# Differential attention layer followed by a routed mixture-of-experts feed-forward

A Trainium2 kernel in raw Bass, and a series of changes to it. Each change is traced through the code, then its result is given.

The kernel runs three phases, `project`, `attend` and `experts`, each a block with one instruction stream per engine. `project` normalises the input, multiplies it by the weights in high and low halves, and stores the parts. `attend` walks `STEPS` steps through a ring of `RING` slots: the tensor engine fills score and maximum banks, the vector engine reduces the maxima, the scalar engine takes `Exp`, and the gpsimd engine cuts the masked triangles and mixes the results. `experts` loops over batches and over `NX` experts in each, and mixes and routes the next batch while the present one is computed. Within a block, order between engines, and between most dependent instructions of one engine, comes from counted semaphores, several of which start from an offset that stands for free buffers.

## The inputs

The reference program's inputs, by name, type and shape:

~~~text
L0_attn_x: float32 [4, 512, 256]
L0_attn_Wq: float32 [256, 256]
L0_attn_Wk: float32 [256, 256]
L0_attn_Wv: float32 [256, 256]
L0_attn_Wo: float32 [256, 256]
L0_attn_lq1: float32 [8]
L0_attn_lk1: float32 [8]
L0_attn_lq2: float32 [8]
L0_attn_lk2: float32 [8]
L0_ffn_router_weight: float32 [16, 256]
L0_ffn_e_bias: float32 [16]
L0_ffn_w_up: float32 [16, 256, 128]
L0_ffn_w_down: float32 [16, 128, 256]
L0_ffn_shared_up: float32 [256, 512]
L0_ffn_shared_down: float32 [512, 256]
~~~

## The kernel

This version passes the check below. Parts that the changes do not touch are left out, as marked.

~~~python
import math
from contextlib import ExitStack
from collections import namedtuple
import concourse.bass as bass
from concourse import mybir
F32 = mybir.dt.float32
F32R = mybir.dt.float32r
BF16 = mybir.dt.bfloat16
ALU = mybir.AluOpType
ACT = mybir.ActivationFunctionType
AX = mybir.AxisListType
P = 128
LAMBDA_INIT = 0.8 - 0.6 * math.exp(-0.3 * 12)
EPS = 1e-5
GROUPS = 4
MASKED = -2.0e38
FAR = -1.0e30
class Shapes:
    pass
class Tensors:
    pass
def named(found):
    return namedtuple("Named", sorted(found))(**found)
def allocator(nc, stack, where, block=""):
    def tensor(name, shape, dt=F32):
        where[name] = stack.enter_context(nc.sbuf_tensor(block + name, list(shape), dt))
    def banks(name, n):
        where[name] = [stack.enter_context(nc.psum_tensor(f"{block}{name}{i}", [P, 512], F32))
                                for i in range(n)]
    def sems(names):
        for name in names.split():
            where[name] = stack.enter_context(nc.semaphore(block + name))
    return tensor, banks, sems
def chained(eng, semaphore, base=0):
    count = [0]
    def link(ins):
        count[0] += 1
        ins.then_inc(semaphore, 1)
        eng.wait_ge(semaphore, base + count[0])
    link.count = count
    return link
def stand(eng, passed):
    eng.sem_inc(passed, 1)
def matmul3(pe, o, w, m, start=True, stop=True):
# ... lines 45 to 64 left out
PARTS_STORED = (4 * 2 + 1) * 16
STORED_EARLY = 2
# ... lines 67 to 78 left out
STEP_LOADS = 1 + 4
def project(nc, D, K, S):
    B, T, E, TB, KC, G, HD, VD, VW = D.B, D.T, D.E, D.TB, D.KC, D.G, D.HD, D.VD, D.VW
    made = {}
    with ExitStack() as st:
# ... lines 84 to 91 left out
        tensor("std", [P, TB])
        tensor("rstd", [P, TB])
        made["xT_h"], made["xT_l"] = K.ffn_h[:, 0:2 * KC, :], K.ffn_l[:, 0:2 * KC, :]
        tensor("table", [P, 1])
        tensor("lam_in", [P, 4, HD])
        tensor("lam_pr", [P, 2, HD])
        banks("ps_t", KC)
        banks("ps_qk", 4)
        banks("ps_v", 2)
        w_loaded = [st.enter_context(nc.semaphore(f"w_loaded{n}")) for n in range(4)]
        x_loaded = [st.enter_context(nc.semaphore(f"x_loaded{n}")) for n in range(TB + B - 1)]
        sems("passed lam_loaded eps_set ident_set ones_set masks_set rings_set w_high w_low table_in dve_step var_ready "
             "std_ready xn_ready xT_turned xTh_ready xTl_ready qk_done v_done ph_ready pl_ready "
             "v_copied")
        M = named(made)
        LN_STEPS = 2 * TB
        block = st.enter_context(nc.Block())
        @block.sync
        def _(sp):
            for b in range(B):
                for t in range(TB) if b == 0 else (None,):
                    tiles = slice(t, t + 1) if b == 0 else slice(b * TB, (b + 1) * TB)
                    sp.dma_start(M.x[:, tiles], S.x.rearrange("b (t p) e -> p (b t) e", p=P)[:, tiles]
                                 ).then_inc(x_loaded[t if b == 0 else TB - 1 + b], 16)
            def store(b):
                sp.wait_ge(M.ph_ready, 4 * b + 4)
                sp.wait_ge(M.pl_ready, 4 * b + 4 + 4)
                sp.wait_ge(M.v_copied, TB * b + TB + 4)
                store_parts(sp, D, K, S, b)
            store(0)
            sp.wait_ge(M.rings_set, 2)
            sp.wait_ge(K.parts_stored, PARTS_STORED)
            for j in range(D.RING):
                load_kq(sp, D, K, S, j, j)
                if j < D.RING - 1:
                    load_v(sp, K, S, j, j)
            for b in range(1, STORED_EARLY):
                store(b)
        @block.scalar
        def _(act):
# ... lines 132 to 135 left out
            def high(n):
                act.wait_ge(w_loaded[n], 16)
                act.copy(M.w_h[:, n] if n < 3 else K.wo_h[:, :, :], M.w_raw[:, n]).then_inc(M.w_high, 1)
            def spread(b):
                act.wait_ge(M.var_ready, b + 1)
                act.activation(M.std[:, :], M.mv[:, :, 1], ACT.Sqrt, bias=K.eps_col[:, 0:1]
                               ).then_inc(M.std_ready, 1)
# ... lines 143 to 147 left out
            def parts_high(b):
                for c in range(4):
                    act.wait_ge(M.qk_done, 4 * b + c + 1)
                    act.activation(entry(K.part_h, 4 * b + c), M.ps_qk[c][:, :], ACT.Copy,
                                   scale=D.SCALE if c < KC else 1.0).then_inc(M.ph_ready, 1)
            def values(b):
                act.wait_ge(M.v_done, b + 3)
                for t in range(TB):
                    act.copy(K.v_stage[:, bass.ds(b, 1), :, t, :, 0:VD].rearrange("p o g h d -> p (o g) h d"),
                             M.ps_v[t // 2][:, (t % 2) * E:(t % 2 + 1) * E].rearrange(
                                 "p (g h d) -> p g h d", g=G, d=VD)).then_inc(M.v_copied, 1)
            act.activation(M.table[:, :], K.eps_col[:, :], ACT.Sqrt).then_inc(M.table_in, 1)
            for n in range(3):
# ... lines 161 to 169 left out
                spread(b + 1)
                parts_high(b)
                turned_high(b + 1)
                values(b)
            parts_high(B - 1)
            values(B - 1)
        @block.gpsimd
        def _(pool):
            pool.sem_inc(M.v_copied, 4)
            pool.sem_inc(M.v_done, 2)
            pool.sem_inc(M.xT_turned, 1)
            pool.sem_inc(M.xTl_ready, KC)
            pool.sem_inc(M.pl_ready, 4)
# ... lines 183 to 188 left out
            def low(n):
                high_half = M.w_h[:, n] if n < 3 else K.wo_h[:, :, :]
                low_half = M.w_l[:, n] if n < 3 else K.wo_l[:, :, :]
                pool.wait_ge(M.w_high, n + 1)
                pool.tensor_tensor(low_half, M.w_raw[:, n], high_half.bitcast(F32),
                                   ALU.subtract).then_inc(M.w_low, 1)
            pool.memset(K.v_stage[:, :, :, :, :, :], 1.0).then_inc(M.ones_set, 1)
            for n in range(3):
# ... lines 197 to 211 left out
        def _(dve):
            def x_tile(b, t):
                return entry(M.x, b * TB + t)
            def norm(b):
# ... lines 216 to 228 left out
                for t in range(TB):
                    dve.tensor_scalar(M.xn[:, t, :], x_tile(b, t), M.mv[:, t, 0:1],
                                      M.rstd[:, t:t + 1], ALU.subtract, ALU.mult).then_inc(M.xn_ready, 1)
            def turned_low(b):
                for c in range(KC):
                    dve.wait_ge(M.xTh_ready, KC * b + c + 1)
                    at = KC * (b % 2) + c
                    dve.tensor_tensor(entry(M.xT_l, at), M.ps_t[c][:, :], entry(M.xT_h, at).bitcast(F32),
                                      ALU.subtract).then_inc(M.xTl_ready, 1)
            def parts_low(b):
                for c in range(4):
                    dve.wait_ge(M.ph_ready, 4 * b + c + 1)
                    dve.scalar_tensor_tensor(entry(K.part_l, 4 * b + c), M.ps_qk[c][:, :],
                                             D.SCALE if c < KC else 1.0,
                                             entry(K.part_h, 4 * b + c).bitcast(F32), ALU.mult,
                                             ALU.subtract).then_inc(M.pl_ready, 1)
            norm(0)
            for b in range(1, B):
# ... lines 247 to 251 left out
                turned_low(b + 1)
            parts_low(B - 1)
            link = chained(dve, M.dve_step, LN_STEPS * B)
            dve.wait_ge(M.lam_loaded, 64)
            pairs = M.lam_in[:, :, :].rearrange("p (a two) d -> p a two d", two=2)
            link(dve.tensor_tensor(M.lam_pr[:, :, :], pairs[:, :, 0, :], pairs[:, :, 1, :], ALU.mult))
            dve.tensor_reduce(K.lam_sum[:, :], M.lam_pr[:, :, :], AX.X, ALU.add).then_inc(K.lam_dot, 1)
        @block.tensor
        def _(pe):
            pe.wait_ge(M.ident_set, 2)
            def turn(b):
                pe.wait_ge(M.xTl_ready, KC * b + KC)
                for t in range(TB):
# ... lines 265 to 282 left out
            def values(b, j):
                pe.wait_ge(M.w_low, 3)
                pe.wait_ge(M.v_copied, 4 * b + 4)
                for t in range(TB):
                    for c in range(KC):
                        ins = matmul3(pe, M.ps_v[t // 2][:, (t % 2) * E:(t % 2 + 1) * E],
                                      [x[:, KC * j + c, t * P:(t + 1) * P] for x in (M.xT_h, M.xT_l)],
                                      [w[:, 2, c, :] for w in (M.w_h, M.w_l)],
                                      start=c == 0, stop=c == KC - 1)
                ins.then_inc(M.v_done, 1)
# ... lines 293 to 302 left out
def mix_tensors(D, tensor):
    H = D.G * 2 * D.TB
# ... lines 305 to 315 left out
def rows_T(K, b, low, c):
    return K.q_ring[:, bass.ds(1 + b % 2, 1), 2 * low + c, :].rearrange("p o t -> p (o t)")
def tiles_of(D, halves):
    return [t for h in halves for t in range(h * D.TB // 2, (h + 1) * D.TB // 2)]
def square(pool, D, K, M, b, halves=(0, 1)):
    n = D.G // 2
    for h in halves:
# ... lines 323 to 325 left out
def head_spread(act, D, K, M, b):
    act.wait_ge(K.mean_ready, b + 1)
    act.activation(M.head_std[:, :], M.mean_sq[:, :], ACT.Sqrt, bias=K.eps_col[:, 0:1],
                   scale=1.0 / D.VD).then_inc(K.head_std_ready, 1)
def heads_high(act, D, K, M, b):
    act.wait_ge(K.heads_turned, b + 1)
    for c in range(D.KC):
        act.copy(heads_T(K, 0, c), M.ps_t[c][:, :]).then_inc(K.aTh_ready, 1)
def spread(act, D, K, M, b):
    act.wait_ge(K.var_ready, b + 1)
    act.activation(M.std[:, :], M.mv[:, :, 1], ACT.Sqrt, bias=K.eps_col[:, 0:1]
                   ).then_inc(K.std_ready, 1)
# ... lines 338 to 341 left out
def mean_square(dve, D, K, M, b):
    dve.wait_ge(K.squared, 2 * b + 2)
    dve.tensor_reduce(M.mean_sq[:, :], M.square[:, :, :], AX.X, ALU.add).then_inc(K.mean_ready, 1)
def head_scale(dve, D, K, M, b):
    link = chained(dve, K.dve_step, D.MIX_STEPS * b)
    dve.wait_ge(K.head_std_ready, b + 1)
    link(dve.reciprocal(M.head_rstd[:, :], M.head_std[:, :]))
    link(dve.tensor_scalar(M.head_rstd[:, :], M.head_rstd[:, :], 1.0 - LAMBDA_INIT, None, ALU.mult))
def norm_heads(dve, D, K, M, b, halves=(0, 1)):
    if 0 in halves:
        dve.wait_ge(K.rows_turned, b + 1)
    heads = entries(K.attn, b * D.G, D.G).rearrange("p g (t h d) -> p g t h d", t=D.TB, d=D.VD)
    scale = M.head_rstd[:, :].rearrange("p (g t h) -> p g t h", t=D.TB, h=2)
    for t in tiles_of(D, halves):
        dve.tensor_tensor(M.normed[:, t, :].rearrange("p (g h d) -> p g h d", g=D.G, d=D.VD),
                          heads[:, :, t], scale[:, :, t].unsqueeze(3).to_broadcast([P, D.G, 2, D.VD]),
                          ALU.mult).then_inc(K.heads_normed, 1)
def heads_low(dve, D, K, M, b, halves=(0, 1)):
    for c in halves:
        dve.wait_ge(K.aTh_ready, D.KC * b + c + 1)
        dve.tensor_tensor(heads_T(K, 1, c), M.ps_t[c][:, :], heads_T(K, 0, c).bitcast(F32),
                          ALU.subtract).then_inc(K.aTl_ready, 1)
def add_rows(dve, D, K, M, b, halves=(0, 1)):
    dve.wait_ge(K.x_loaded, 16 * b + 16)
    dve.wait_ge(K.projected, b + 1)
    for pair in halves:
        rows = entries(K.x_sb, b * D.TB + 2 * pair, 2).rearrange("p t e -> p (t e)")
        dve.tensor_tensor(rows, rows, M.ps_x[pair][:, :], ALU.add).then_inc(K.dve_step, 1)
def row_stats(dve, D, K, M, b, halves=(0, 1)):
    base = D.MIX_STEPS * b + 2
    if 0 in halves:
        dve.wait_ge(K.dve_step, base + 2)
        stand(dve, M.passed)
    for t in tiles_of(D, halves):
        dve.bn_stats(M.stats[:, t, :], entry(K.x_sb, b * D.TB + t)).then_inc(K.dve_step, 1)
    if 1 not in halves:
        return
    dve.wait_ge(K.dve_step, base + 2 + D.TB)
    stand(dve, M.passed)
    for t in range(D.TB):
        dve.bn_aggr(M.mv[:, t, :], M.stats[:, t, :]).then_inc(
            K.var_ready if t == D.TB - 1 else K.dve_step, 1)
def norm_rows(dve, D, K, M, b, halves=(0, 1)):
    if 0 in halves:
        dve.wait_ge(K.std_ready, b + 1)
        dve.reciprocal(M.rstd[:, :], M.std[:, :]).then_inc(K.dve_step, 1)
        dve.wait_ge(K.dve_step, D.MIX_STEPS * b + 4 + 2 * D.TB)
        dve.wait_ge(K.heads_turned, b + 1)
    for t in tiles_of(D, halves):
        dve.tensor_scalar(M.normed[:, t, :], entry(K.x_sb, b * D.TB + t), M.mv[:, t, 0:1],
                          M.rstd[:, t:t + 1], ALU.subtract, ALU.mult).then_inc(K.rows_normed, 1)
def rows_low(dve, D, K, M, b, halves=(0, 1)):
    for c in halves:
        dve.wait_ge(K.xTh_ready, D.KC * b + c + 1)
        dve.tensor_tensor(rows_T(K, b, 1, c), M.ps_t[c][:, :], rows_T(K, b, 0, c).bitcast(F32),
                          ALU.subtract).then_inc(K.xTl_ready, 1)
def turn_heads(pe, D, K, M, b):
    pe.wait_ge(K.heads_normed, D.TB * b + D.TB)
    pe.wait_ge(K.y_ready, 2 * b + 2)
    turn(pe, D, K, M, K.heads_turned)
def turn_rows(pe, D, K, M, b):
    pe.wait_ge(K.rows_normed, D.TB * b + D.TB)
    turn(pe, D, K, M, K.rows_turned)
def turn(pe, D, K, M, semaphore):
    for c in range(D.KC):
        for t in range(D.TB):
            ins = pe.transpose(M.ps_t[c][:, t * P:(t + 1) * P],
                               M.normed[:, t, c * P:(c + 1) * P], K.ident[:, :])
    ins.then_inc(semaphore, 1)
def project_heads(pe, D, K, M, b):
    pe.wait_ge(K.aTl_ready, D.KC * b + D.KC)
    pe.wait_ge(K.comb_copied, b + 1)
    for t in range(D.TB):
        for c in range(D.KC):
            ins = matmul3(pe, M.ps_x[t // 2][:, (t % 2) * D.E:(t % 2 + 1) * D.E],
                          [heads_T(K, low, c)[:, t * P:(t + 1) * P] for low in range(2)],
                          [w[:, c, :] for w in (K.wo_h, K.wo_l)],
                          start=c == 0, stop=c == D.KC - 1)
    ins.then_inc(K.projected, 1)
def attend(nc, D, K, S):
    T, TB, VD, VW, SH, ROWS, HD, STEPS = D.T, D.TB, D.VD, D.VW, D.SH, D.ROWS, D.HD, D.STEPS
    RING, E, KC, NS, NX = D.RING, D.E, D.KC, D.NS, D.NX
    ROUNDS = STEPS // RING
    made = {}
    with ExitStack() as st:
# ... lines 427 to 429 left out
        tensor("probs", [P, 5, 2, 512])
        tensor("pv_copy", [P, T])
        tensor("sums_pv", [P, 2, TB, SH, VW])
        tensor("recip", [P, 2, TB, 2, 2])
        tensor("first", [P, TB, 2, VD])
        tensor("second", [P, TB, 2, VD])
        tensor("lam_exp", [P, 2])
        tensor("neg_max", [P, TB, SH])
        tensor("neg_max2", [P, TB, 2, SH], F32R)
        made["ps_s"] = st.enter_context(nc.psum_tensor("ps_s", [P, 2, 2, 512], F32))
        banks("ps_m", 2)
        made["ps_t"] = made["ps_x"] = made["ps_m"]
        banks("ps_pv", 1)
        banks("ps_turn", 1)
        mix_tensors(D, tensor)
        weights_loaded = [st.enter_context(nc.semaphore(f"weights_loaded{j}")) for j in range(2)]
        m_loaded = [st.enter_context(nc.semaphore(f"m_loaded{j}")) for j in range(RING)]
        sems("passed lam_exped lam_step pv_zeroed s_filled exp_done max_filled max_read max_step max_halves m_turned "
             "m_copied weights_high weights_low cut_done pv_stage pv_copied out_turned acc_stored recip_step recip_ready parts_ready mixed")
        M = named(made)
        def chunk(u):
            if u < 2:
                return [(n, 2 * u + n, 0, 0) for n in range(2)]
            if u < 4:
                return [(n, 2 * (u - 2) + n, kb, col) for n in range(2) for kb, col in ((1, 0), (3, 384))]
            return [(s // 2, s, 2, 256 * (s % 2)) for s in range(SH)]
        CHUNKS = 5
        WEIGHT_ROUNDS = NX // RING
        FILLS = [(3, [s]) for s in range(SH)] + [(2, [s]) for s in range(SH)] + [(1, [0, 1]), (1, [2, 3])] \
            + [(0, list(range(SH)))]
        NF = len(FILLS)
        block = st.enter_context(nc.Block())
        @block.sync
        def _(sp):
# ... lines 464 to 482 left out
            def step(i, j, last=False, weights=True):
                if not (last and j > 0):
                    sp.wait_ge(M.pv_stage, 3 * i + 3)
                    load_v(sp, K, S, i + RING - 1, (j - 1) % RING)
                if not (last and j == RING - 1):
                    load_max(i + 1, (j + 1) % RING)
                if weights:
                    load_weights(i, j)
                if not last:
                    sp.wait_ge(M.s_filled, CHUNKS * i + CHUNKS)
                    load_kq(sp, D, K, S, i + RING, j)
            for j in range(RING):
# ... lines 495 to 511 left out
        def _(pool):
# ... lines 513 to 536 left out
            def step(i, j, first=False, weights=True):
                pool.wait_ge(M.exp_done, CHUNKS * i + 2 + 2)
                stand(pool, M.passed)
                cut(M.probs[:, 0:2].rearrange("p u n q -> p (u n) q")[:, :, 0:P])
                pool.wait_ge(M.exp_done, CHUNKS * i + 4 + 2)
                stand(pool, M.passed)
                tiles = M.probs[:, 2:4].rearrange("p u n q -> p (u n) q")
                cut(tiles[:, :, 0:P])
                cut(tiles[:, :, T - P:T])
                pool.wait_ge(M.exp_done, CHUNKS * i + 5 + 2)
                stand(pool, M.passed)
                halves = M.probs[:, 4].rearrange("p n (a q) -> p (n a) q", a=2)
                cut(halves[:, :, 0:P])
                if not first:
                    mix(i - 1, (j - 1) % RING)
                if weights:
                    split_low(i, j)
# ... lines 554 to 567 left out
        def _(act):
# ... lines 569 to 572 left out
            def exp(i, u, parity):
                act.wait_ge(M.s_filled, CHUNKS * i + u + 1)
                act.wait_ge(M.pv_stage, 3 * i + u // 2 + 1)
                act.activation(M.probs[:, u], M.ps_s[:, parity], ACT.Exp).then_inc(M.exp_done, 1)
            def copy_max(i, j):
                act.wait_ge(M.m_turned, i + 1)
                act.copy(M.m_rows[:, j % 2, :], M.ps_turn[0][0:2 * SH, :]).then_inc(M.m_copied, 1)
            def copy_pv(i):
# ... lines 581 to 583 left out
            def split_high(n, j):
                turn = n // 2 if isinstance(n, int) else r_turns[0] * (RING // 2) + j // 2
                act.wait_ge(weights_loaded[j % 2], 32 * (turn + 1))
                act.copy(entry(K.ffn_h, n), M.weights[:, j % 2, :]).then_inc(M.weights_high, 1)
            def step(i, j, first=False, last=False, weights=True):
                exp(i, 0, (CHUNKS * j) % 2)
                if not first:
                    copy_pv(i - 1)
                if not (last and j == RING - 1):
                    copy_max(i + 1, (j + 1) % RING)
                exp(i, 1, (CHUNKS * j + 1) % 2)
                for u in range(2, CHUNKS):
                    exp(i, u, (CHUNKS * j + u) % 2)
                    if last and j == 1 and u == 3:
                        head_spread(act, D, K, M, 0)
                    if last and j == 2 and u == 3:
                        heads_high(act, D, K, M, 0)
                if weights:
                    split_high(i, j)
                if last and j == 3:
                    spread(act, D, K, M, 0)
            act.wait_ge(K.lam_dot, 1)
            act.activation(M.lam_exp[:, :], K.lam_sum[:, :], ACT.Exp).then_inc(M.lam_exped, 1)
            r_turns = [0]
            copy_max(0, 0)
            for j in range(RING):
                step(j, j, first=j == 0)
            with act.Fori(1, WEIGHT_ROUNDS) as r:
                r_turns[0] = r
# ... lines 613 to 622 left out
        def _(dve):
# ... lines 624 to 626 left out
            def reduce(i, j, f, first=False):
                tile, heads = FILLS[f]
                if f == 0 and not first:
                    dve.wait_ge(M.max_halves, i)
                dve.wait_ge(M.max_filled, NF * i + f + 1)
                dve.tensor_reduce(M.neg_max[:, tile, heads[0]:heads[-1] + 1],
                                  M.ps_m[(NF * j + f) % 2][:, 0:len(heads) * (tile + 1) * P]
                                  .rearrange("p (s k) -> p s k", s=len(heads)),
                                  AX.X, ALU.max, negate=True).then_inc(M.max_read, 1)
            def halves(i, first=False):
                dve.wait_ge(M.max_read, NF * i + NF + 2)
                if not first:
                    dve.wait_ge(M.m_turned, i)
                dve.tensor_copy(M.neg_max2[:, :, 0, :], M.neg_max[:, :, :]).then_inc(M.max_step, 1)
                dve.wait_ge(M.max_step, i + 1)
                dve.tensor_tensor(M.neg_max2[:, :, 1, :], M.neg_max[:, :, :],
                                  M.neg_max2[:, :, 0, :].bitcast(F32), ALU.subtract
                                  ).then_inc(M.max_halves, 1)
            def store(i, j):
                dve.wait_ge(M.out_turned, i + 2)
# ... lines 647 to 654 left out
                               ).then_inc(M.recip_step, 1)
                dve.wait_ge(M.recip_step, i + 1)
                odd = r.rearrange("p t h two -> p (t h) two")[:, :, 1]
                dve.tensor_scalar(odd, odd, K.neg_lam[:, 0:1], None, ALU.mult).then_inc(M.recip_ready, 1)
            def step(i, j, first=False, last=False):
                ahead = not (last and j >= RING - 2)
                if last and j == 1:
                    mean_square(dve, D, K, M, 0)
                if last and j == 2:
                    head_scale(dve, D, K, M, 0)
                    norm_heads(dve, D, K, M, 0)
                for f in range(NF):
                    if ahead:
                        reduce(i + 2, (j + 2) % RING, f)
                    if f == 3 and not first:
                        store(i - 1, (j - 1) % RING)
                if ahead:
                    halves(i + 2)
                if last and j == 2:
                    heads_low(dve, D, K, M, 0)
                if last and j == 3:
                    add_rows(dve, D, K, M, 0)
                    row_stats(dve, D, K, M, 0)
                    norm_rows(dve, D, K, M, 0)
            for i in range(2):
                for f in range(NF):
                    reduce(i, i, f, first=i == 0)
                halves(i, first=i == 0)
            link = chained(dve, M.lam_step)
            dve.wait_ge(M.lam_exped, 1)
            link(dve.tensor_tensor(K.neg_lam[:, :], M.lam_exp[:, 1:2], M.lam_exp[:, 0:1], ALU.subtract))
            link(dve.tensor_scalar(K.neg_lam[:, :], K.neg_lam[:, :], -LAMBDA_INIT, None, ALU.add))
            for j in range(RING):
                step(j, j, first=j == 0)
            with dve.Fori(1, ROUNDS - 1) as r:
                for j in range(RING):
                    step(r * RING + j, j)
            for j in range(RING):
# ... lines 693 to 696 left out
        def _(pe):
            rounds = [0]
            pe.matmul(M.ps_pv[0][:, :], K.ident_b[:, :], K.zeros_b[:, :], start=True, stop=True
                      ).then_inc(M.pv_zeroed, 1)
            def scores(i, j, u):
                parity = (CHUNKS * j + u) % 2
                if u == 0:
                    pe.wait_ge(m_loaded[j], 16 * SH * (rounds[0] + 1))
                pe.wait_ge(M.exp_done, CHUNKS * i + u + 1)
                for n, s, kb, col in chunk(u):
                    q0 = kb * P
                    ins = pe.matmul(M.ps_s[:, parity, n, col:col + T - q0],
                                    K.k_ring[:, j, q0:q0 + P], K.q_ring[:, j, s, q0:T],
                                    start=True, stop=True)
                ins.then_inc(M.s_filled, 1)
            def maxima(i, j, f):
                tile, heads = FILLS[f]
                ps = M.ps_m[(NF * j + f) % 2]
                n_k = (tile + 1) * P
                pe.wait_ge(M.max_read, NF * i + f + 1)
                for n, s in enumerate(heads):
                    pe.matmul(ps[:, n * n_k:(n + 1) * n_k],
# ... lines 719 to 721 left out
                pe.matmul(diagonal[:, :, n_k - P:n_k], K.ident_b[:, :], K.mask_b[:, 0:len(heads), :],
                          start=False, stop=True).then_inc(M.max_filled, 1)
            def turn_max(i):
                pe.wait_ge(M.max_halves, i + 1)
                for t in range(TB):
                    ins = pe.transpose(M.ps_turn[0][0:2 * SH, t * P:(t + 1) * P],
                                       M.neg_max2[:, t].bitcast(F32).rearrange("p h s -> p (h s)"),
                                       K.ident[:, :])
                ins.then_inc(M.m_turned, 1)
            def pv(i, j, stage, tiles=None):
                pe.wait_ge(M.cut_done, 4 * i + (1, 3, 4)[stage])
                if stage == 0:
# ... lines 734 to 751 left out
            def step(i, j, first=False, last=False):
                ahead = not (last and j >= RING - 2)
                if ahead:
                    pe.wait_ge(K.kq_loaded[(j + 2) % RING], 16 * STEP_LOADS * (rounds[0] + (j + 2) // RING + 1))
                def more(*fills):
                    if ahead:
                        for f in fills:
                            maxima(i + 2, (j + 2) % RING, f)
                scores(i, j, 0)
                more(0)
                if not first:
                    pv(i - 1, (j - 1) % RING, 2)
                more(1)
                if not (last and j == RING - 1):
                    pe.wait_ge(M.m_copied, i + 1)
                    pe.wait_ge(M.acc_stored, i + 1)
                    turn_max(i + 1)
                scores(i, j, 1)
                more(2)
                scores(i, j, 2)
                if not first:
                    if not (last and j == RING - 1):
                        pe.wait_ge(M.m_copied, i + 2)
                    pe.wait_ge(M.acc_stored, i + 1)
                    turn_out(i - 1)
                more(3)
                if last and j == 2:
                    pe.wait_ge(M.max_read, NF * STEPS + 2)
                    turn_heads(pe, D, K, M, 0)
                scores(i, j, 3)
                more(4)
                pv(i, j, 0)
                more(5)
                scores(i, j, 4)
                more(6)
                more(7)
                pv(i, j, 1, (1,))
                more(8)
                pv(i, j, 1, (3,))
                more(9, 10)
                if last and j == 2:
                    project_heads(pe, D, K, M, 0)
            for i in range(2):
                pe.wait_ge(K.kq_loaded[i], 16 * STEP_LOADS)
                for f in range(NF):
                    maxima(i, i, f)
                    if i == 1 and f == 1:
                        turn_max(0)
            for j in range(RING):
                step(j, j, first=j == 0)
            with pe.Fori(1, ROUNDS - 1) as r:
                rounds[0] = r
                for j in range(RING):
                    step(r * RING + j, j)
# ... lines 806 to 812 left out
def experts(nc, D, K, S):
    B, T, E, TB, KC, G, VD, NE, NX, NS = D.B, D.T, D.E, D.TB, D.KC, D.G, D.VD, D.NE, D.NX, D.NS
    GS = NE // GROUPS
    made = {}
    with ExitStack() as st:
# ... lines 818 to 844 left out
        weight_loaded = [st.enter_context(nc.semaphore(f"weight_loaded{j}")) for j in range(4)]
# ... lines 846 to 848 left out
        M = named(made)
        def later(what, b, n, last):
            if n < NX:
                what(b, n)
            elif not last:
                what(b + 1, n - NX)
        def activate(eng, b, n):
            k = NX * b + n
            if n < NS:
                eng.wait_ge(M.relu_done, k + 1 + 2)
                eng.wait_ge(M.low_done, k + 1)
                left = M.relu[:, n % 2, :]
            else:
                eng.wait_ge(M.weighted, NE * b + n - NS + 1 + 4)
                left = M.act[:, n % 2, :]
            eng.tensor_tensor(M.act[:, n % 2, :], left, M.relu[:, n % 2, :], ALU.mult
                              ).then_inc(M.act_done, 1)
        def low(eng, b, n):
            k = NX * b + n
            eng.wait_ge(M.high_done, k + 1 + 2)
            eng.wait_ge(M.down_done, k + 1)
            eng.tensor_tensor(M.act_l[:, n % 2, :], M.act[:, n % 2, :], M.act_h[:, n % 2, :].bitcast(F32),
                              ALU.subtract).then_inc(M.low_done, 1)
# ... lines 872 to 889 left out
            def batch(b, first=False, last=False):
                for e in range(NE):
                    load_weight(b, e)
                    if e == 4 and not first:
                        store_out(b - 1, 0)
                        store_out(b - 1, 1)
                if not last:
                    store_comb(b + 1)
# ... lines 898 to 905 left out
        def _(pool):
# ... lines 907 to 935 left out
            def batch(b, first=False, last=False):
                if first:
                    shared(b)
                else:
                    for n in range(NS):
                        if n < 2 and not last:
                            next_square(b, n)
                        if n == 0:
                            pool.wait_ge(M.act_done, NX * b + 2)
                        activate(pool, b, n)
                for n in range(NS, NX):
                    weigh(b, n)
# ... lines 948 to 952 left out
        def _(act):
# ... lines 954 to 978 left out
            def copy_out(b):
                act.wait_ge(M.down_done, NX * b + NX + 2)
                act.wait_ge(M.out_turned, 2 * b + 2)
                for c in range(KC):
# ... lines 983 to 992 left out
            def batch(b, first=False, last=False):
                for n in range(NX):
                    later(relu, b, n + 2, last)
                    later(high, b, n + 1, last)
                    if first and n == 2:
                        copy_comb(0)
                        head_spread(act, D, K, M, 1)
                    if not last:
                        if n == 1 and not first:
                            head_spread(act, D, K, M, b + 1)
                        if n == 5:
                            heads_high(act, D, K, M, b + 1)
                        if n == 8:
                            spread(act, D, K, M, b + 1)
                        if n == 10:
                            rows_high(act, D, K, M, b + 1)
                        if n == 11:
                            copy_logits(b + 1)
                        if n == 12:
                            score(b + 1)
                        if n == 19:
                            copy_comb(b + 1)
                copy_out(b)
# ... lines 1016 to 1020 left out
        def _(dve):
            STEPS = D.MIX_STEPS
            def over(x, n):
                return x[:, :].unsqueeze(2).to_broadcast([P, TB, n])
            def top_keys(link, vals, n):
                key = M.top_key[:, :, 0:n]
                link(dve.tensor_reduce(M.top_val[:, :], vals, AX.X, ALU.max))
# ... lines 1028 to 1033 left out
            def top_one(link, vals, n, hot):
                top_hot(link, n, hot)
                link(dve.scalar_tensor_tensor(vals, hot, FAR, vals, ALU.mult, ALU.add))
            def top_other(link, n, hot, both):
                top_hot(link, n, hot)
                link(dve.tensor_tensor(both, both, hot, ALU.add))
            def route(b, part):
# ... lines 1041 to 1063 left out
                elif part == 5:
                    top_other(link, GROUPS, groups[1], groups[0])
                    link(dve.tensor_tensor(
                        M.biased[:, :, :].rearrange("p t (g k) -> p t g k", g=GROUPS),
                        M.biased[:, :, :].rearrange("p t (g k) -> p t g k", g=GROUPS),
                        groups[0].unsqueeze(3).to_broadcast([P, TB, GROUPS, GS]), ALU.mult))
                elif part in (6, 8):
                    top_keys(link, M.biased[:, :, :], NE)
                elif part == 7:
                    top_one(link, M.biased[:, :, :], NE, chosen)
                elif part == 9:
                    top_other(link, NE, other, chosen)
                elif part == 10:
                    link(dve.tensor_tensor(chosen, chosen, M.score[:, :, :], ALU.mult))
                    link(dve.tensor_reduce(M.top_val[:, :], chosen, AX.X, ALU.add))
                    link(dve.tensor_scalar(M.top_val[:, :], M.top_val[:, :], 1e-20, None, ALU.add))
                else:
                    link(dve.reciprocal(M.top_val[:, :], M.top_val[:, :]))
                    dve.wait_ge(M.comb_turned, b + 1)
                    dve.tensor_tensor(M.comb[:, :, :], chosen, over(M.top_val, NE), ALU.mult
                                      ).then_inc(M.comb_ready, 1)
            def add_out(b, pair):
                dve.wait_ge(M.out_turned, 2 * b + pair + 1 + 2)
                dve.wait_ge(M.y_stored, 32 * b + 16)
                rows = entries(K.x_sb, b * TB + 2 * pair, 2)
                dve.tensor_tensor(M.y[:, pair].rearrange("p t e -> p (t e)"),
                                  rows.rearrange("p t e -> p (t e)"), M.ps_t[pair][:, :], ALU.add
                                  ).then_inc(K.y_ready, 1)
            dve.sem_inc(M.high_done, 2)
            dve.wait_ge(M.rw_high, 1)
            dve.tensor_tensor(M.rw_l[:, :, 0:NE], M.ps_x[0][:, 0:KC * NE].rearrange("p (c e) -> p c e", c=KC),
                              M.rw_h[:, :, 0:NE].bitcast(F32), ALU.subtract).then_inc(M.rw_low, 1)
            dve.wait_ge(M.order_set, NE)
            dve.wait_ge(K.router_loaded, 32)
            for part in range(12):
                route(0, part)
            def batch(b, first=False, last=False):
                def next_mix(n):
                    if n == 0:
                        mean_square(dve, D, K, M, b + 1)
                    if n == 1:
                        head_scale(dve, D, K, M, b + 1)
                    if n in (3, 4):
                        norm_heads(dve, D, K, M, b + 1, halves=(n - 3,))
                    if n == 5:
                        heads_low(dve, D, K, M, b + 1)
                    if n == 6:
                        add_rows(dve, D, K, M, b + 1)
                    if n == 7:
                        row_stats(dve, D, K, M, b + 1)
                    if n == 9:
                        norm_rows(dve, D, K, M, b + 1)
                    if n == 10:
                        rows_low(dve, D, K, M, b + 1)
                    if 13 <= n < 19:
                        route(b + 1, 2 * (n - 13))
                        route(b + 1, 2 * (n - 13) + 1)
                for n in range(NX):
                    if not (first and n + 1 < NS):
                        later(lambda b, n: low(dve, b, n), b, n + 1, last)
                    if NS <= n + 2 < NX:
                        activate(dve, b, n + 2)
                    if n in (1, 2) and not first:
                        add_out(b - 1, n - 1)
                    if not last:
                        next_mix(n)
            batch(0, first=True)
            with dve.Fori(1, B - 1) as b:
                batch(b)
            batch(B - 1, last=True)
            add_out(B - 1, 0)
            add_out(B - 1, 1)
        @block.tensor
        def _(pe):
# ... lines 1138 to 1152 left out
            def turn_comb(b):
                pe.wait_ge(M.comb_ready, b + 1)
                for t in range(TB):
                    ins = pe.transpose(M.ps_x[0][0:NE, t * P:(t + 1) * P], M.comb[:, t, :], K.ident[:, :])
                ins.then_inc(M.comb_turned, 1)
            def up(b, n):
                pe.wait_ge(M.relu_done, NX * b + n + 1)
                for c in range(KC):
                    ins = matmul3(pe, M.ps_h[n % 2][:, :], [w[:, n, c * P:(c + 1) * P] for w in (K.ffn_h, K.ffn_l)],
# ... lines 1162 to 1164 left out
            def down(b, n):
                if n == 0:
                    pe.wait_ge(M.out_copied, KC * b + KC)
                pe.wait_ge(M.low_done, NX * b + n + 1 + 2)
                for c in range(KC):
                    ins = matmul3(pe, M.ps_o[c][:, :],
# ... lines 1171 to 1192 left out
            def batch(b, first=False, last=False):
                for n in range(NX):
                    later(up, b, n + 2, last)
                    if not first and n < 2:
                        turn_out(b - 1, n)
                    if first and n == 3:
                        turn_comb(0)
                    if not last:
                        if n == 5:
                            turn_heads(pe, D, K, M, b + 1)
                        if n == 6:
                            project_heads(pe, D, K, M, b + 1)
                        if n == 10:
                            turn_rows(pe, D, K, M, b + 1)
                        if n == 11:
                            logits(b + 1)
                        if n == 12:
                            turn_logits(b + 1)
                        if n == 19:
                            turn_comb(b + 1)
                    down(b, n)
# ... lines 1214 to 1219 left out
def layer_kernel(nc, x, wq, wk, wv, wo, lq1, lk1, lq2, lk2, router_w, e_bias, w_up, w_down,
                 shared_up, shared_down, out):
    D, S = Shapes(), Tensors()
# ... lines 1223 to 1243 left out
    S.q = nc.dram_tensor("q_halves", [D.STEPS, D.SH, D.HD, 3, D.T], F32R, kind="Internal").ap()
    S.k = nc.dram_tensor("k_halves", [D.STEPS, D.SH, D.HD, 3, D.T], F32R, kind="Internal").ap()
    S.v = nc.dram_tensor("values", [D.STEPS, P, D.TB * 2 * D.VW], F32, kind="Internal").ap()
    S.comb = nc.dram_tensor("comb_rows", [D.NE, D.B * D.T], F32, kind="Internal").ap()
    with ExitStack() as ctx:
# ... lines 1249 to 1257 left out
        with ExitStack() as attention:
# ... lines 1259 to 1267 left out
            kept["x_sb"] = kept["v_stage"][:].rearrange("p b g t h w -> p (b g t h w)")[
                :, 0:D.B * D.TB * D.E].rearrange("p (n e) -> p n e", e=D.E)
            for name in ("x_loaded squared mean_ready head_std_ready dve_step heads_normed heads_turned "
                         "aTh_ready aTl_ready projected var_ready std_ready rows_normed rows_turned "
                         "xTh_ready xTl_ready y_ready comb_copied router_loaded").split():
                kept[name] = attention.enter_context(nc.semaphore("mix_" + name))
            tensor("lam_sum", [P, 2])
            kept["lam_dot"] = attention.enter_context(nc.semaphore("lam_dot"))
            tensor("rw_raw", [D.NE, D.E])
            tensor("bias", [P, D.NE])
            kept["parts_stored"] = attention.enter_context(nc.semaphore("parts_stored"))
            for name in ("kq_loaded", "v_loaded"):
                kept[name] = [attention.enter_context(nc.semaphore(f"{name}{j}")) for j in range(D.RING)]
            K = named(kept)
# ... lines 1282 to 1284 left out
_INS = ['L0_attn_x', 'L0_attn_Wq', 'L0_attn_Wk', 'L0_attn_Wv', 'L0_attn_Wo', 'L0_attn_lq1', 'L0_attn_lk1',
        'L0_attn_lq2', 'L0_attn_lk2', 'L0_ffn_router_weight', 'L0_ffn_e_bias', 'L0_ffn_w_up',
        'L0_ffn_w_down', 'L0_ffn_shared_up', 'L0_ffn_shared_down']
def kernel(**inputs):
# ... lines 1289 to 1294 left out
    for name in _INS:
        a = _np.ascontiguousarray(inputs[name])
        arrays[f"in_{name}_dram"] = a
        args.append(nc.dram_tensor(f"in_{name}_dram", a.shape, _mybir.dt.from_np(a.dtype), kind="ExternalInput").ap())
    shape = inputs['L0_attn_x'].shape
    out = nc.dram_tensor("out_0_dram", shape, _mybir.dt.float32, kind="ExternalOutput").ap()
# ... lines 1301 to 1304 left out
~~~

## The check

Each version is built for the chip and then run in the instruction-level simulator with its race detector on. The run must end, and the outputs must be finite and agree with the reference within bounds. A version can fail by a data race (a PSUM bank conflict among them), a semaphore race, a deadlock, NaN or inf, wrong values, a read of memory that it has not written, or a refusal by the build. The simulator fills memory that was never written with NaN and refuses most reads of bytes that still belong to an earlier tile.

## Change 1, to the kernel above

~~~diff
--- before.py
+++ after.py
@@ -95,6 +95,8 @@
         tensor("table", [P, 1])
         tensor("lam_in", [P, 4, HD])
         tensor("lam_pr", [P, 2, HD])
+        tensor("lam_sum", [P, 2])
+        tensor("lam_exp", [P, 2])
         banks("ps_t", KC)
         banks("ps_qk", 4)
         banks("ps_v", 2)
@@ -102,7 +104,7 @@
         x_loaded = [st.enter_context(nc.semaphore(f"x_loaded{n}")) for n in range(TB + B - 1)]
         sems("passed lam_loaded eps_set ident_set ones_set masks_set rings_set w_high w_low table_in dve_step var_ready "
              "std_ready xn_ready xT_turned xTh_ready xTl_ready qk_done v_done ph_ready pl_ready "
-             "v_copied")
+             "v_copied lam_dot lam_exped")
         M = named(made)
         LN_STEPS = 2 * TB
         block = st.enter_context(nc.Block())
@@ -173,6 +175,8 @@
                 values(b)
             parts_high(B - 1)
             values(B - 1)
+            act.wait_ge(M.lam_dot, 1)
+            act.activation(M.lam_exp[:, :], M.lam_sum[:, :], ACT.Exp).then_inc(M.lam_exped, 1)
         @block.gpsimd
         def _(pool):
             pool.sem_inc(M.v_copied, 4)
@@ -255,7 +259,10 @@
             dve.wait_ge(M.lam_loaded, 64)
             pairs = M.lam_in[:, :, :].rearrange("p (a two) d -> p a two d", two=2)
             link(dve.tensor_tensor(M.lam_pr[:, :, :], pairs[:, :, 0, :], pairs[:, :, 1, :], ALU.mult))
-            dve.tensor_reduce(K.lam_sum[:, :], M.lam_pr[:, :, :], AX.X, ALU.add).then_inc(K.lam_dot, 1)
+            dve.tensor_reduce(M.lam_sum[:, :], M.lam_pr[:, :, :], AX.X, ALU.add).then_inc(M.lam_dot, 1)
+            dve.wait_ge(M.lam_exped, 1)
+            link(dve.tensor_tensor(K.neg_lam[:, :], M.lam_exp[:, 1:2], M.lam_exp[:, 0:1], ALU.subtract))
+            link(dve.tensor_scalar(K.neg_lam[:, :], K.neg_lam[:, :], -LAMBDA_INIT, None, ALU.add))
         @block.tensor
         def _(pe):
             pe.wait_ge(M.ident_set, 2)
@@ -433,7 +440,6 @@
         tensor("recip", [P, 2, TB, 2, 2])
         tensor("first", [P, TB, 2, VD])
         tensor("second", [P, TB, 2, VD])
-        tensor("lam_exp", [P, 2])
         tensor("neg_max", [P, TB, SH])
         tensor("neg_max2", [P, TB, 2, SH], F32R)
         made["ps_s"] = st.enter_context(nc.psum_tensor("ps_s", [P, 2, 2, 512], F32))
@@ -444,7 +450,7 @@
         mix_tensors(D, tensor)
         weights_loaded = [st.enter_context(nc.semaphore(f"weights_loaded{j}")) for j in range(2)]
         m_loaded = [st.enter_context(nc.semaphore(f"m_loaded{j}")) for j in range(RING)]
-        sems("passed lam_exped lam_step pv_zeroed s_filled exp_done max_filled max_read max_step max_halves m_turned "
+        sems("passed pv_zeroed s_filled exp_done max_filled max_read max_step max_halves m_turned "
              "m_copied weights_high weights_low cut_done pv_stage pv_copied out_turned acc_stored recip_step recip_ready parts_ready mixed")
         M = named(made)
         def chunk(u):
@@ -594,16 +600,14 @@
                 exp(i, 1, (CHUNKS * j + 1) % 2)
                 for u in range(2, CHUNKS):
                     exp(i, u, (CHUNKS * j + u) % 2)
-                    if last and j == 1 and u == 3:
-                        head_spread(act, D, K, M, 0)
                     if last and j == 2 and u == 3:
                         heads_high(act, D, K, M, 0)
                 if weights:
                     split_high(i, j)
+                if last and j == 1:
+                    head_spread(act, D, K, M, 0)
                 if last and j == 3:
                     spread(act, D, K, M, 0)
-            act.wait_ge(K.lam_dot, 1)
-            act.activation(M.lam_exp[:, :], K.lam_sum[:, :], ACT.Exp).then_inc(M.lam_exped, 1)
             r_turns = [0]
             copy_max(0, 0)
             for j in range(RING):
@@ -658,8 +662,6 @@
                 dve.tensor_scalar(odd, odd, K.neg_lam[:, 0:1], None, ALU.mult).then_inc(M.recip_ready, 1)
             def step(i, j, first=False, last=False):
                 ahead = not (last and j >= RING - 2)
-                if last and j == 1:
-                    mean_square(dve, D, K, M, 0)
                 if last and j == 2:
                     head_scale(dve, D, K, M, 0)
                     norm_heads(dve, D, K, M, 0)
@@ -670,6 +672,8 @@
                         store(i - 1, (j - 1) % RING)
                 if ahead:
                     halves(i + 2)
+                if last and j == 1:
+                    mean_square(dve, D, K, M, 0)
                 if last and j == 2:
                     heads_low(dve, D, K, M, 0)
                 if last and j == 3:
@@ -680,10 +684,6 @@
                 for f in range(NF):
                     reduce(i, i, f, first=i == 0)
                 halves(i, first=i == 0)
-            link = chained(dve, M.lam_step)
-            dve.wait_ge(M.lam_exped, 1)
-            link(dve.tensor_tensor(K.neg_lam[:, :], M.lam_exp[:, 1:2], M.lam_exp[:, 0:1], ALU.subtract))
-            link(dve.tensor_scalar(K.neg_lam[:, :], K.neg_lam[:, :], -LAMBDA_INIT, None, ALU.add))
             for j in range(RING):
                 step(j, j, first=j == 0)
             with dve.Fori(1, ROUNDS - 1) as r:
@@ -795,8 +795,8 @@
                 pe.wait_ge(K.kq_loaded[i], 16 * STEP_LOADS)
                 for f in range(NF):
                     maxima(i, i, f)
-                    if i == 1 and f == 1:
-                        turn_max(0)
+                if i == 0:
+                    turn_max(0)
             for j in range(RING):
                 step(j, j, first=j == 0)
             with pe.Fori(1, ROUNDS - 1) as r:
@@ -1271,8 +1271,6 @@
                          "aTh_ready aTl_ready projected var_ready std_ready rows_normed rows_turned "
                          "xTh_ready xTl_ready y_ready comb_copied router_loaded").split():
                 kept[name] = attention.enter_context(nc.semaphore("mix_" + name))
-            tensor("lam_sum", [P, 2])
-            kept["lam_dot"] = attention.enter_context(nc.semaphore("lam_dot"))
             tensor("rw_raw", [D.NE, D.E])
             tensor("bias", [P, D.NE])
             kept["parts_stored"] = attention.enter_context(nc.semaphore("parts_stored"))
~~~

The change moves the `lam_exp` and `neg_lam` computation from `attend` into `project`, and shifts `head_spread`, `mean_square` and the first `turn_max` within `attend`. Two things are to be checked: whether the `M.dve_step`, `lam_dot` and `lam_exped` counts in `project` order every write and read up to the final `K.neg_lam`, and whether the moved calls in `attend` leave no cycle of waits among the engines.

`link` raises `M.dve_step` and waits for `LN_STEPS * B` plus its own count, so `M.lam_pr` is complete at count 1 before the reduce reads it. The reduce raises `lam_dot` to 1, which the scalar engine awaits at the end of its block; its `Exp` raises `lam_exped` to 1, which the vector engine awaits. The subtract completes at count 2 and `tensor_scalar` at count 3. The Trainium skill (VectorE: DVE Perf Modes) names a semaphore as a cure here, since the DRAIN does not make a same-engine read-after-write safe. `store` reads `K.neg_lam` on that queue behind count 3, so every access is ordered.

In `attend`, `NF` is 11. `turn_max(0)` needs `halves(0)`, which needs `max_read` 13, that is 11 reads plus the offset 2; all 11 fills precede it. In last step `j == 1`, `mean_square` follows reduces, `store` and `halves`, whose tensor work waits on `exp` calls; all five precede `head_spread`. The squares came ahead of `exp(i, 4)` in the kernel above. `head_scale` waits in `j == 2`, so no cycle exists.

Verdict: it passes the check.

Result: the version passed the check.

## Change 2, on top of change 1

~~~diff
--- before.py
+++ after.py
@@ -1000,7 +1000,7 @@
                     if not last:
                         if n == 1 and not first:
                             head_spread(act, D, K, M, b + 1)
-                        if n == 5:
+                        if n == 4:
                             heads_high(act, D, K, M, b + 1)
                         if n == 8:
                             spread(act, D, K, M, b + 1)
@@ -1067,17 +1067,14 @@
                         M.biased[:, :, :].rearrange("p t (g k) -> p t g k", g=GROUPS),
                         M.biased[:, :, :].rearrange("p t (g k) -> p t g k", g=GROUPS),
                         groups[0].unsqueeze(3).to_broadcast([P, TB, GROUPS, GS]), ALU.mult))
-                elif part in (6, 8):
-                    top_keys(link, M.biased[:, :, :], NE)
-                elif part == 7:
+                elif part == 3:
                     top_one(link, M.biased[:, :, :], NE, chosen)
-                elif part == 9:
-                    top_other(link, NE, other, chosen)
-                elif part == 10:
+                elif part == 4:
+                    top_other(link, M.biased[:, :, :], NE, other, chosen)
+                else:
                     link(dve.tensor_tensor(chosen, chosen, M.score[:, :, :], ALU.mult))
                     link(dve.tensor_reduce(M.top_val[:, :], chosen, AX.X, ALU.add))
                     link(dve.tensor_scalar(M.top_val[:, :], M.top_val[:, :], 1e-20, None, ALU.add))
-                else:
                     link(dve.reciprocal(M.top_val[:, :], M.top_val[:, :]))
                     dve.wait_ge(M.comb_turned, b + 1)
                     dve.tensor_tensor(M.comb[:, :, :], chosen, over(M.top_val, NE), ALU.mult
@@ -1098,35 +1095,27 @@
             for part in range(12):
                 route(0, part)
             def batch(b, first=False, last=False):
-                def next_mix(n):
-                    if n == 0:
+                def next_mix(n, half):
+                    stages = {3: norm_heads, 4: heads_low, 6: add_rows, 7: row_stats, 9: norm_rows, 10: rows_low}
+                    if n == 0 and half == 0:
                         mean_square(dve, D, K, M, b + 1)
-                    if n == 1:
+                    if n == 2 and half == 0:
                         head_scale(dve, D, K, M, b + 1)
-                    if n in (3, 4):
-                        norm_heads(dve, D, K, M, b + 1, halves=(n - 3,))
-                    if n == 5:
-                        heads_low(dve, D, K, M, b + 1)
-                    if n == 6:
-                        add_rows(dve, D, K, M, b + 1)
-                    if n == 7:
-                        row_stats(dve, D, K, M, b + 1)
-                    if n == 9:
-                        norm_rows(dve, D, K, M, b + 1)
-                    if n == 10:
-                        rows_low(dve, D, K, M, b + 1)
+                    if n in stages:
+                        stages[n](dve, D, K, M, b + 1, halves=(half,))
                     if 13 <= n < 19:
-                        route(b + 1, 2 * (n - 13))
-                        route(b + 1, 2 * (n - 13) + 1)
+                        route(b + 1, 2 * (n - 13) + half)
                 for n in range(NX):
                     if not (first and n + 1 < NS):
                         later(lambda b, n: low(dve, b, n), b, n + 1, last)
+                    if not last:
+                        next_mix(n, 0)
                     if NS <= n + 2 < NX:
                         activate(dve, b, n + 2)
                     if n in (1, 2) and not first:
                         add_out(b - 1, n - 1)
                     if not last:
-                        next_mix(n)
+                        next_mix(n, 1)
             batch(0, first=True)
             with dve.Fori(1, B - 1) as b:
                 batch(b)
@@ -1198,7 +1187,7 @@
                     if first and n == 3:
                         turn_comb(0)
                     if not last:
-                        if n == 5:
+                        if n == 4:
                             turn_heads(pe, D, K, M, b + 1)
                         if n == 6:
                             project_heads(pe, D, K, M, b + 1)
~~~

The change renumbers the later branches of `route`, splits the next batch's mixing stages around `activate` on the vector engine, and moves `turn_heads` and `heads_high` to `n == 4`. Two things are to be checked: whether the part numbers passed to `route` run each branch once and in order, and whether each call of `top_other` passes the arguments that its definition takes.

`range(12)` passes parts 0 to 11. In the version it starts from, the final `else` writes `M.comb` and raises `comb_ready`, which `turn_comb` counts once a batch, so parts 0 to 4 are taken by tests ahead of `elif part == 5`. The new tests `part == 3` and `part == 4` stand behind those and are never true. Parts 6 to 11 match no test, and all six enter `else`.

Part 6 therefore begins with `link(dve.tensor_tensor(chosen, chosen, M.score[:, :, :], ALU.mult))`. `chosen` is the one-hot over `NE` experts, and the calls that fill it at that width, `top_one` and `top_other`, are the two now unreachable. The multiply reads bytes that were never written for it; a chip would weigh experts by stale data.

`top_other(link, n, hot, both)` takes four arguments and the new call passes five, but that line is never executed. Six passes would also raise `comb_ready` six times a batch; the unwritten read is the first instruction of the first pass.

Verdict: it reads memory that it has not written, or goes out of bounds.

Result: the version read memory that it had not written, or went out of bounds.

~~~text
RuntimeError: Attempt to read data for sbuf tensor experts_first_hot (id: 76) accessed memory that's potentially conflicting with
  - attend_probs (line 26, 
~~~

## Change 3, to the kernel above

~~~diff
--- before.py
+++ after.py
@@ -594,16 +594,14 @@
                 exp(i, 1, (CHUNKS * j + 1) % 2)
                 for u in range(2, CHUNKS):
                     exp(i, u, (CHUNKS * j + u) % 2)
-                    if last and j == 1 and u == 3:
-                        head_spread(act, D, K, M, 0)
                     if last and j == 2 and u == 3:
                         heads_high(act, D, K, M, 0)
                 if weights:
                     split_high(i, j)
+                if last and j == 1:
+                    head_spread(act, D, K, M, 0)
                 if last and j == 3:
                     spread(act, D, K, M, 0)
-            act.wait_ge(K.lam_dot, 1)
-            act.activation(M.lam_exp[:, :], K.lam_sum[:, :], ACT.Exp).then_inc(M.lam_exped, 1)
             r_turns = [0]
             copy_max(0, 0)
             for j in range(RING):
~~~

The change removes the `Exp` activation into `M.lam_exp` and its `lam_dot` wait from the scalar engine in `attend`, and moves `head_spread` after `split_high`. Two things are to be checked: whether `head_spread` in its new place still runs between `mean_square` and `head_scale` without a cycle of waits, and whether the vector engine's wait on `M.lam_exped` has an increment that satisfies it.

`mean_square` still opens the vector engine's last step `j == 1` and raises `K.mean_ready` to 1, which `head_spread` now awaits behind the five `exp` calls. `exp(i, 4)` needs `scores(i, j, 4)`, issued behind fills 0 to 5, which the vector engine reads in that same step. `head_scale` waits for `head_std_ready` only in `j == 2`, so this move closes no cycle.

After `halves(1)` the vector engine executes `dve.wait_ge(M.lam_exped, 1)`. The deleted activation carried `.then_inc(M.lam_exped, 1)`, the increment this wait counts, so the semaphore stays 0. By then 22 reduces are done and `max_read`, with the offset 2 of its waits, is 24.

In step 0 the tensor engine's `maxima(2, 2, f)` needs 23, 24, then 25 at `f` 2, and stops there. `scores(0, 0, 2)` stands behind it, so `s_filled` stays 2 while `exp(0, 2)` needs 3. The gpsimd engine needs `exp_done` 6 and has 4. The reduce that would give 25 stands behind the `lam_exped` wait, so every engine stays parked.

Verdict: it deadlocks.

Result: the version deadlocked.

~~~text
DeadlockException: Deadlock detected!
simulate(): machine quiescent with 35 timeline(s) still parked — deadlock:
  core 0 I-1323: parked on SemWait { wait: SyncWait { sync_type: semaphore, id: 173, ant_name: Some("attend_exp_done"), wait_mode: sem_ge_imm, wait_value: Some(6), wait_reg: None }, receive_overhead_ns: 8 }
  core 0 I-1824: parked on SemWait { wait: SyncWait { sync_type: semaphore, id: 172, ant_name: Some("attend_s_filled"), wait_mode: sem_ge_imm, wait_value: Some(3), wait_reg: None }, receive_overhead_ns: 4 }
  core 0 I-2475: parked on SemWait { wait: SyncWait { sync_type: semaphore, id: 169, ant_name: Some("attend_lam_exped"), wait_mode: sem_ge_imm, wait_value: Some(1), wait_reg: None }, receive_overhead_ns: 7 }
[cut]
~~~

## Change 4, on top of change 1

~~~diff
--- before.py
+++ after.py
@@ -1000,7 +1000,7 @@
                     if not last:
                         if n == 1 and not first:
                             head_spread(act, D, K, M, b + 1)
-                        if n == 5:
+                        if n == 4:
                             heads_high(act, D, K, M, b + 1)
                         if n == 8:
                             spread(act, D, K, M, b + 1)
@@ -1095,38 +1095,35 @@
                               M.rw_h[:, :, 0:NE].bitcast(F32), ALU.subtract).then_inc(M.rw_low, 1)
             dve.wait_ge(M.order_set, NE)
             dve.wait_ge(K.router_loaded, 32)
-            for part in range(12):
+            for part in range(6):
                 route(0, part)
             def batch(b, first=False, last=False):
-                def next_mix(n):
-                    if n == 0:
-                        mean_square(dve, D, K, M, b + 1)
-                    if n == 1:
-                        head_scale(dve, D, K, M, b + 1)
-                    if n in (3, 4):
-                        norm_heads(dve, D, K, M, b + 1, halves=(n - 3,))
-                    if n == 5:
-                        heads_low(dve, D, K, M, b + 1)
-                    if n == 6:
-                        add_rows(dve, D, K, M, b + 1)
-                    if n == 7:
-                        row_stats(dve, D, K, M, b + 1)
-                    if n == 9:
-                        norm_rows(dve, D, K, M, b + 1)
-                    if n == 10:
-                        rows_low(dve, D, K, M, b + 1)
-                    if 13 <= n < 19:
-                        route(b + 1, 2 * (n - 13))
-                        route(b + 1, 2 * (n - 13) + 1)
                 for n in range(NX):
                     if not (first and n + 1 < NS):
                         later(lambda b, n: low(dve, b, n), b, n + 1, last)
-                    if NS <= n + 2 < NX:
-                        activate(dve, b, n + 2)
+                    if not (first and n + 2 < NS):
+                        later(lambda b, n: activate(dve, b, n), b, n + 2, last)
                     if n in (1, 2) and not first:
                         add_out(b - 1, n - 1)
                     if not last:
-                        next_mix(n)
+                        if n == 0:
+                            mean_square(dve, D, K, M, b + 1)
+                        if n == 2:
+                            head_scale(dve, D, K, M, b + 1)
+                        if n == 3:
+                            norm_heads(dve, D, K, M, b + 1)
+                        if n == 4:
+                            heads_low(dve, D, K, M, b + 1)
+                        if n == 6:
+                            add_rows(dve, D, K, M, b + 1)
+                        if n == 7:
+                            row_stats(dve, D, K, M, b + 1)
+                        if n == 9:
+                            norm_rows(dve, D, K, M, b + 1)
+                        if n == 10:
+                            rows_low(dve, D, K, M, b + 1)
+                        if 13 <= n < 19:
+                            route(b + 1, n - 13)
             batch(0, first=True)
             with dve.Fori(1, B - 1) as b:
                 batch(b)
@@ -1198,7 +1195,7 @@
                     if first and n == 3:
                         turn_comb(0)
                     if not last:
-                        if n == 5:
+                        if n == 4:
                             turn_heads(pe, D, K, M, b + 1)
                         if n == 6:
                             project_heads(pe, D, K, M, b + 1)
~~~

The change runs `route` over six parts, has the vector engine call `activate` through `later`, and moves `head_scale`, `norm_heads`, `heads_low`, `turn_heads` and `heads_high` to other iterations. Two things are to be checked: whether each expert's `activate` is issued exactly once across the vector and gpsimd engines, and whether the parts passed to `route` reach the branch that writes `M.comb` and increments `comb_ready`.

In batch 0 the vector engine issues `activate` from expert `NS` on, and in the last two iterations `later` turns the call into `activate(dve, 1, 0)` and `activate(dve, 1, 1)`. In batch 1 `first` is false, so it issues the remaining experts as well. The gpsimd engine still runs `activate(pool, b, n)` for `n in range(NS)`. From batch 1 each shared expert is issued twice, with two writers of one `M.act` slot and two increments of `act_done`. That fault lies at the end of batch 0 and beyond.

`route` keeps its twelve parts; the final `else`, for part 11, writes `M.comb` and carries `.then_inc(M.comb_ready, 1)`. `range(6)` passes 0 to 5, and `route(b + 1, n - 13)` with `n` from 13 to 18 passes 0 to 5 again. `comb_ready` stays 0.

In batch 0 at `n == 3` the tensor engine enters `turn_comb(0)`, which needs 1. `down(0, 3)` stands behind it, so `down_done` reaches at most 3 plus its offset 2, while `copy_out(0)` needs `NX + 2`. No remaining instruction releases the wait, so the run cannot end.

Verdict: it deadlocks.

Result: the version deadlocked.

~~~text
DeadlockException: Deadlock detected!
simulate(): machine quiescent with 40 timeline(s) still parked — deadlock:
  core 0 I-4454: parked on SemWait { wait: SyncWait { sync_type: semaphore, id: 117, ant_name: Some("mix_comb_copied"), wait_mode: sem_ge_imm, wait_value: Some(2), wait_reg: None }, receive_overhead_ns: 0 }
  core 0 I-4767: parked on SemWait { wait: SyncWait { sync_type: semaphore, id: 190, ant_name: Some("weight_loaded0"), wait_mode: sem_ge_imm, wait_value: Some(16), wait_reg: None }, receive_overhead_ns: 8 }
  core 0 I-5117: parked on SemWait { wait: SyncWait { sync_type: semaphore, id: 205, ant_name: Some("experts_comb_turned"), wait_mode: sem_ge_imm, wait_value: Some(2), wait_reg: None }, receive_overhead_ns: 4 }
[cut]
~~~
